# A change to a kernel

A Trainium2 kernel in raw Bass. Each change is traced through the code before it is run; then its result is given, and at the end why.

## The kernel

This version passes the check below. Parts that the changes do not touch are left out, as marked.

~~~python
from contextlib import ExitStack
import concourse.bass as bass
from concourse import mybir
F32 = mybir.dt.float32
BF16 = mybir.dt.bfloat16
F16 = mybir.dt.float16
I32 = mybir.dt.int32
ALU = mybir.AluOpType
ACT = mybir.ActivationFunctionType
AX_X = mybir.AxisListType.X
# ... lines 11 to 16 stand in the diff
SG = 4
DW = 3
CHUNK_W = 16
HBATCH = 4
HTILE = 4
# ... lines 22 to 28 left out
SETW = 33
def ceil_div(a, b):
    return (a + b - 1) // b
def gnn_program(nc, x, src, dst, typ, rel, msg_w, msg_b, upd_w, upd_b, gate_w, gate_b,
                W1l, b1l, W1r, W2l, b2l, W2r, out):
    N, D = x.shape
    E = src.shape[0]
    NREL = rel.shape[0]
    C = D // 4
    DH = D // P
    assert D == 256
    NB = ceil_div(N, P)
# ... lines 41 to 43 left out
    EFULL = E // P
    EREM = E - EFULL * P
    NG = ceil_div(NCH, GC)
    EB = ceil_div(NG * GC, P)
    RK = next(k for k in range(ceil_div(NREL, P), NREL + 1) if NREL % k == 0)
    RP = NREL // RK
# ... lines 50 to 55 left out
    SGC = SG * GC
    SGW = 8 * ceil_div(int(SGC * P * N / E) + 24, 8)
# ... lines 58 to 64 stand in the diff
    SLOPE = GC * P * N / E
    SLACK = ceil_div(3 * int(E ** 0.5) * N, E)
# ... lines 67 to 73 stand in the diff
    table_rel = nc.dram_tensor("table_relations", (NREL, RW), F32, kind="Internal").ap()
    counts = nc.dram_tensor("edge_counts", (WD * DW, P, NB, SGW), BF16, kind="Internal").ap()
    tables = [nc.dram_tensor(f"table_h{k}", (N, D), F32, kind="Internal").ap() for k in (1, 2, 3)]
    with ExitStack() as ctx:
        def sem(name):
            return ctx.enter_context(nc.semaphore(name))
        def sb(name, shape, dt=F32, scope=None):
            return (scope or ctx).enter_context(nc.sbuf_tensor(name, shape, dt))
        bank = [ctx.enter_context(nc.psum_tensor(f"bank{i}", [P, 512], F32)) for i in range(8)]
# ... lines 83 to 85 left out
        agg = arena[:, 0:DH * AGGW].rearrange("p (h n) -> p h n", h=DH)
# ... lines 87 to 89 left out
        row_w = {"block_rows": max(NB * TW, sum(pass0_w.values())), "rel_parts": RK * 3 * RW // 2, "seg_row": AGGW}
# ... lines 91 to 93 left out
        def lent_rows(name, rows=P, widths=pass0_w):
            at = sum(w for n, w in list(widths.items())[:list(widths).index(name)])
            return rows_arena[0:rows, at:at + widths[name]]
        type_idx = sb("type_idx", [P, EB * P], I32)
        src_idx = sb("src_idx", [P, EB * P], I32)
        dst_f = sb("dst_f", [P, EB * P])
        dst_local = sb("dst_local", [P, NG * GC])
        base0 = sb("base0", [P, NG])
        base_cur = sb("base_cur", [P, NG])
        base_int = sb("base_int", [1, NG], I32)
        base_step = sb("base_step", [P, 1])
# ... lines 105 to 111 stand in the diff
        ddst = sb("ddst", [P, NB])
        s_sum = sb("s_sum", [P, NB])
# ... lines 114 to 124 left out
        seg_row = lent_rows("seg_row", SETW, row_w)
        pick = sb("pick", [SETW, 2], F32, pass0)
        setup = ExitStack()
        def lent(name, rows=P):
            at = sum(w for n, w in list(arena_w.items())[:list(arena_w).index(name)])
# ... lines 130 to 231 left out
        with nc.Block() as block:
# ... lines 233 to 252 left out
            def _(act):
# ... lines 254 to 273 left out
                for i, n in enumerate(w_order):
                    act.wait_ge(s_wT, i + 1)
                    ps = turned_bank[:, :]
# ... lines 277 to 289 left out
            def _(pool):
                done = [0]
                def step(ins):
                    done[0] += 1
                    ins.then_inc(s_pool, 1)
                    pool.wait_ge(s_pool, done[0])
                pool.memset(x_rows[:, NB - 1, :], 0.0).then_inc(s_x_pad, 1)
                step(pool.memset(ident[:], 0.0))
                step(pool.affine_select(out=ident[:], in_=ident[:], compare_op=ALU.not_equal, fill=1.0,
                                        base=0, pattern=[[-1, P]], channel_multiplier=1))
                pool.memset(ones[:], 1.0).then_inc(s_const, 1)
                pool.iota(iota_b[:], pattern=[[1, P]], base=0, channel_multiplier=0,
# ... lines 302 to 308 stand in the diff
                pool.iota(least[:, 0, :], pattern=[[1, NG]], base=0, channel_multiplier=0,
                          allow_small_or_imprecise_dtypes=True).then_inc(s_const, 1)
                pool.wait_ge(s_w, 16 * n_w_dmas)
                for a, n in enumerate(("msg", "upd")):
# ... lines 313 to 319 left out
                    pool.sem_inc(s_K, 1)
# ... lines 321 to 351 left out
            def _(dve):
                done = [0]
                def step(ins):
                    done[0] += 1
                    ins.then_inc(s_v, 1)
                    dve.wait_ge(s_v, done[0])
# ... lines 358 to 375 left out
                def window_base():
# ... lines 377 to 380 left out
                    dve.sem_inc(s_first_cp, 1)
                    step(dve.tensor_scalar(least[:, 1, :], least[:, 0, :], SLOPE, -float(SLACK), ALU.mult, ALU.add))
                    step(dve.tensor_scalar(least[:, 2, :], least[:, 1, :], 2.0 * SLACK, None, ALU.add))
                    step(dve.tensor_tensor(least[:, 0, :], base0[0:1, :], least[:, 1, :], ALU.is_lt))
                    step(dve.tensor_tensor(least[:, 1, :], base0[0:1, :], least[:, 2, :], ALU.is_gt))
# ... lines 386 to 400 stand in the diff
                    step(dve.scalar_tensor_tensor(out=src_dst_key[:], in0=idx_f[:, 1, C0:C0 + NDP], scalar=float(CHUNK_W),
                                                  in1=from_first, op0=ALU.mult, op1=ALU.add))
# ... lines 403 to 520 left out
        def pass0_tiles():
            return (lent_rows("types_i", RP).bitcast(I32).rearrange("p (r e) -> p r e", r=TYPES),
                    lent_rows("types_h", RP).bitcast(F16).rearrange("p (r e) -> p r e", r=2),
                    lent_rows("type_hot", RP).bitcast(BF16).rearrange("p (r k e) -> p r k e", r=2, k=RK),
                    lent_rows("msg").rearrange("p (r c f) -> p r c f", r=2, c=GC))
        def edge_pass(k):
# ... lines 527 to 530 left out
            with ExitStack() as tmp, ExitStack() as rctx:
                def lsem(name):
                    return rctx.enter_context(nc.semaphore(f"{name}_{k}"))
# ... lines 534 to 538 left out
                s_hot_d = lsem("s_hotd")
                s_seg = lsem("s_seg")
                s_add = lsem("s_add")
                s_free = lsem("s_free")
# ... lines 543 to 568 left out
                with nc.Fori(0, rounds) as _round:
                    with nc.Block() as block:
# ... lines 571 to 615 left out
                        def _(dve):
# ... lines 617 to 620 left out
                            dve.tensor_copy(base_int[:, :], base_cur[0:1, :]).then_inc(s_base, 1)
                            if first:
                                dve.memset(types_i, 0).then_inc(s_init, 1)
                                dve.memset(msg, 0.0).then_inc(s_base, 1)
                                dve.wait_ge(s_base, 3)
                                dve.memset(msg[:, :, :, D + SETW - 1], 1.0).then_inc(s_base, 1)
                            dve.wait_ge(s_base, 4 if first else 2)
                            def type_hots(g):
                                dve.wait_ge(s_types_h, g + 1)
                                if g >= 2:
                                    dve.wait_ge(s_rel_mm, GC * (g - 1))
                                for kk in range(RK):
                                    last = dve.tensor_scalar(type_hot[:, g % 2, kk, :], types_h[:, g % 2, :],
                                                             type_id[:, kk:kk + 1], None, ALU.is_equal)
                                last.then_inc(s_type_hot, 1)
                            def window_hots(g):
# ... lines 637 to 643 stand in the diff
                            def messages(g):
                                dve.wait_ge(s_rows[g % ring], rows_full(g))
                                if g >= 2:
                                    dve.wait_ge(s_seg, g - 1)
# ... lines 648 to 652 left out
                                dve.wait_ge(s_msg, GC * g + chunks_of(g))
                                dve.sem_inc(s_free, 1)
                            def add_window(g):
                                dve.wait_ge(s_seg, g + 1)
                                if g >= 1:
                                    dve.wait_ge(s_add, g)
                                at = dve.value_load(base_int[0:1, g:g + 1], min_val=0, max_val=N - 1)
                                ps = seg_bank[g % 2][:, 0:DH * WINDOW].rearrange("p (h w) -> p h w", h=DH)
                                if first:
                                    dst_row = seg_row[:, bass.ds(at, WINDOW)]
                                    dve.tensor_tensor(dst_row, dst_row,
                                                      seg_bank[g % 2][0:SETW, DH * WINDOW:(DH + 1) * WINDOW], ALU.add)
                                dst_cols = agg[:, :, bass.ds(at, WINDOW)]
                                dve.tensor_tensor(dst_cols, dst_cols, ps, ALU.add).then_inc(s_add, 1)
# ... lines 667 to 763 left out
        def node_stage(k):
# ... lines 765 to 768 left out
            with ExitStack() as tmp:
                def lsem(name):
                    stage_sems.append(tmp.enter_context(nc.semaphore(f"{name}_n{k}")))
                    return stage_sems[-1]
# ... lines 773 to 847 left out
                        def step(ins):
                            track(ins)
                            dve.wait_ge(s_c, done[0])
# ... lines 851 to 871 left out
                                step(dve.scalar_tensor_tensor(out=vec[:, b % 2, :], in0=bias["msg"][:, :],
                                                              scalar=s_sum[:, b:b + 1], in1=ps,
                                                              op0=ALU.mult, op1=ALU.add))
# ... lines 875 to 983 left out
        def one_round_layer(k):
            first, final = k == 0, k == 3
            norm = first or final
            ring = RING0 if first else RING
# ... lines 988 to 992 left out
            groups = NG if first else G0
# ... lines 994 to 1012 stand in the diff
                return P if order[j] < NFULL else NREM
            def counts_at(slot):
# ... lines 1015 to 1018 left out
            assert all(a + 2 < t for a, t in zip(split_slot, split_step))
# ... lines 1020 to 1025 stand in the diff
            with ExitStack() as tmp:
                layer_sems = []
# ... lines 1028 to 1048 stand in the diff
                    s_types = [lsem(f"s_types{i}") for i in range(TYPES)]
                    s_types_h, s_type_hot, s_rel_mm, s_msg = (lsem(n) for n in ("s_typesh", "s_typehot", "s_relmm", "s_msg"))
# ... lines 1051 to 1054 left out
                    s_count_out = [lsem(f"s_count_out{i}") for i in range(COUNT_BUFS)]
                    s_rdeg, s_ddst, s_vT, s_vT_cp, s_o = (
# ... lines 1057 to 1062 stand in the diff
                    hT = sb(f"fhT{k}", [P, 2, D], F32, tmp)
                    parts = (lent_rows("parts", P, split_w).bitcast(BF16)
# ... lines 1065 to 1068 left out
                    s_batch = [lsem(f"s_batch{i}") for i in range(2)]
                    s_tile = [lsem(f"s_tile{i}") for i in range(ATILES)]
# ... lines 1071 to 1077 stand in the diff
                def node_tile(j):
                    return work[:, j % WORK, :]
                def tile_of(u):
# ... lines 1081 to 1084 left out
                with nc.Block() as block:
                    @block.gpsimd
# ... lines 1087 to 1093 stand in the diff
                                    out=rows[:, g % ring, c, :], out_offset=None, in_=table[:, :],
                                    in_offset=bass.IndirectOffsetOnAxis(ap=src_idx[:, col:col + 1], axis=0),
                                ).then_inc(s_rows[g % ring], 16)
                            for i, c in enumerate(pool_rel(g)):
# ... lines 1098 to 1101 left out
                                ).then_inc(s_rows[g % ring], 16)
                    @block.sync
                    def _(sp):
# ... lines 1105 to 1114 stand in the diff
                            n, b = rows_of(j), order[j]
                            sp.dma_start(h_in[0:n, j % HB, :], table[b * P:b * P + n, :]).then_inc(s_h[j % HB], 16)
# ... lines 1117 to 1138 left out
                        def load_tile(t):
                            if t >= ATILES:
                                sp.wait_ge(s_tile_used, t - ATILES + 1)
                            w, hi = t // TPW, t % TPW * HTILE
# ... lines 1143 to 1187 left out
                    def _(act):
# ... lines 1189 to 1195 stand in the diff
                                        act.copy(types_h[:, g % 2, :], types_i[:, g % TYPES, :]).then_inc(s_types_h, 1)
                            if not first:
                                for i, (b, n) in enumerate(batches_h):
                                    half = h_batch[:, i % 2, 0:n, :]
                                    if s == split_slot[i]:
                                        act.wait_ge(s_batch[i % 2], 16 * sum(batch_dmas(q) for q in range(i % 2, i + 1, 2)))
                                        act.copy(parts[:, b:b + n, 0, :], half).then_inc(s_part1, 1)
                                    if s == split_slot[i] + 1:
                                        act.wait_ge(s_rest, i + 1)
                                        act.copy(parts[:, b:b + n, 1, :], half).then_inc(s_part2, 1)
                                for j in at(s, -1):
# ... lines 1207 to 1209 left out
                                    act.copy(hT[:, j % 2, :], bank[6][:, 0:D]).then_inc(s_hT_cp, 1)
                            if first:
# ... lines 1212 to 1214 left out
                                for b in at(s, 3):
# ... lines 1216 to 1218 left out
                                    act.copy(vT[:, b % 2, :], bank[7][:, 0:D]).then_inc(s_vT_cp, 1)
# ... lines 1220 to 1223 left out
                            else:
# ... lines 1225 to 1230 stand in the diff
                        def track(ins):
                            done[0] += 1
                            ins.then_inc(s_c, 1)
                        def step(ins):
                            track(ins)
                            dve.wait_ge(s_c, done[0])
# ... lines 1237 to 1267 stand in the diff
                            if g >= 2:
                                dve.wait_ge(s_seg, g - 1)
                            for c in range(chunks_of(g)):
# ... lines 1271 to 1276 left out
                                dve.tensor_tensor(msg[:, g % 2, c, 0:D + 1], relation,
# ... lines 1278 to 1295 stand in the diff
                            dve.tensor_scalar(lo_hot[:, i % 2, :], iota_b[:, :], src_lo[:, i:i + 1], None, ALU.is_equal)
                            dve.tensor_scalar(key_hot[:, i % 2, :], iota_key[:, :], src_dst_key[:, i:i + 1], None,
                                              ALU.is_equal).then_inc(s_count_hot, 1)
                        def count_add(i):
# ... lines 1300 to 1306 left out
                            at_col = dve.value_load(chunk_at[0:1, i:i + 1], min_val=0, max_val=SGW - CHUNK_W)
# ... lines 1308 to 1315 left out
                        def split_rest(i):
# ... lines 1317 to 1319 left out
                            dve.tensor_tensor(half, half, parts[:, b:b + n, 0, :], ALU.subtract).then_inc(s_rest, 1)
                        def split_last(i):
# ... lines 1322 to 1324 left out
                            dve.tensor_tensor(parts[:, b:b + n, 2, :], h_batch[:, i % 2, 0:n, :],
# ... lines 1326 to 1332 stand in the diff
                                for h in range(DH):
                                    cols = agg[:, h, bass.ds(at_col, SGW)]
# ... lines 1335 to 1337 left out
                            dve.sem_inc(s_dense_added, 1)
# ... lines 1339 to 1343 left out
                        def clear(b):
                            dve.memset(agg[:, :, b * P:(b + 1) * P], 0.0)
                        def take(b):
                            dve.wait_ge(s_a, b + 1)
                            ps = sum_bank[b % 2][:, 0:D]
                            if first:
                                dve.wait_ge(s_ddst, b + 1)
                                dve.wait_ge(s_work[b % WORK], 16 * (b // WORK + 1))
                                if b >= 2:
                                    dve.wait_ge(s_vT, b - 1)
                                step(dve.scalar_tensor_tensor(out=vec[:, b % 2, :], in0=bias["msg"][:, :],
                                                              scalar=s_sum[:, b:b + 1], in1=ps,
                                                              op0=ALU.mult, op1=ALU.add))
                                dve.scalar_tensor_tensor(out=vec[:, b % 2, :], in0=vec[:, b % 2, :],
                                                         scalar=ddst[:, b:b + 1], in1=node_tile(b),
                                                         op0=ALU.mult, op1=ALU.add).then_inc(s_take, 1)
# ... lines 1360 to 1377 left out
                        def give(b):
# ... lines 1379 to 1381 left out
                            dve.sem_inc(s_y, 1)
# ... lines 1383 to 1388 left out
                        def normalise(b):
                            dve.wait_ge(s_std, b + 1)
                            dve.tensor_scalar(node_tile(b), node_tile(b), mv[:, b, 0:1], rstd[:, 1, b:b + 1],
                                              ALU.subtract, ALU.mult).then_inc(s_ready, 1)
                        if first:
                            for g in range(min(2, NG)):
                                type_hots(g)
                            for i in counts_at(0):
# ... lines 1397 to 1405 stand in the diff
                                if s + 2 < NG:
# ... lines 1407 to 1409 left out
                                for i in counts_at(s):
# ... lines 1411 to 1418 stand in the diff
                                for i in range(len(batches_h)):
                                    if split_slot[i] + 1 == s:
# ... lines 1421 to 1428 stand in the diff
                                for b in at(s, 2):
# ... lines 1430 to 1445 left out
                    def _(pe):
                        def relations(g):
                            pe.wait_ge(s_type_hot, g + 1)
                            for c in range(chunks_of(g)):
# ... lines 1450 to 1452 left out
                                if r >= 2:
                                    before, chunk = made[r - 2]
# ... lines 1455 to 1486 stand in the diff
                                pe.wait_ge(s_counted, i)
                            for h, (lo, hi) in enumerate(halves):
# ... lines 1489 to 1516 left out
                        def z_product(j):
                            pe.wait_ge(s_hT_cp, j + 1)
                            if j >= 1:
                                pe.wait_ge(s_take, j)
                            for h in range(DH):
                                last = pe.matmul(bank[7][:, 0:D], hT[:, j % 2, h * P:(h + 1) * P], wT[Wr][:, h, :],
                                                 start=(h == 0), stop=(h == DH - 1))
# ... lines 1524 to 1538 stand in the diff
                                pe.wait_ge(s_take, before)
                            for h in range(DH):
                                last = pe.matmul(sum_bank[j % 2][:, 0:D], agg[:, h, b * P:(b + 1) * P],
                                                 wT[Wl][:, h, :], start=(h == 0), stop=(h == DH - 1))
                            last.then_inc(s_a, 1)
                        def turn(b):
                            pe.wait_ge(s_take, b + 1)
# ... lines 1546 to 1559 left out
                        for s in range(slots):
                            if first:
                                if s < NG:
# ... lines 1563 to 1568 stand in the diff
                                    product(b)
                                for b in at(s, 3):
                                    turn(b)
# ... lines 1572 to 1581 stand in the diff
                                    if unit_slot[u] == s:
# ... lines 1583 to 1599 left out
def kernel(**inputs):
# ... lines 1601 to 1606 left out
    for name in _INS:
        a = _np.ascontiguousarray(inputs[name])
        arrays[f"in_{name}_dram"] = a
        args.append(nc.dram_tensor(f"in_{name}_dram", a.shape, _mybir.dt.from_np(a.dtype), kind="ExternalInput").ap())
# ... lines 1611 to 1614 left out
~~~

## The check

Each version is built for the chip and then run in the instruction-level simulator with its race detector on. The run must end, and the outputs must be finite and agree with the reference within bounds. A version can fail by a data race, a semaphore race, a deadlock, NaN or inf, wrong values, a read of memory that it has not written, or a refusal by the build. The simulator fills memory that was never written with NaN and refuses most reads of bytes that still belong to an earlier tile.

## Change 1, to the kernel above

~~~diff
--- before.py
+++ after.py
@@ -11,6 +11,8 @@
 P = 128
 WINDOW = 48
 GC = 4
+GW = 3
+WIDE = 128
 TYPES = 3
 POOL_REL = ((0, 1),)
 RING0, RING = 4, 4
@@ -58,7 +60,7 @@
     HH = ceil_div(NB, 2)
     TPW = ceil_div(NB, HTILE)
     assert G0 > 0 and DW * SGW <= 512 and HH * CHUNK_W <= 512 and NG + NDP <= 508
-    AGGW = NB * P + max(WINDOW, SGW)
+    AGGW = NB * P + max(WINDOW, WIDE, SGW)
     TW = D + 4
     RW = D + 2
     assert N < PAD_DST and EB <= 8 and NB <= 128
@@ -67,7 +69,7 @@
     def first_dst_at_least(g):
         return int(SLOPE * g - SLACK) - 1
     def dst_below(g):
-        return int(SLOPE * g + SLACK) + 2 + WINDOW
+        return int(SLOPE * g + SLACK) + 2 + WIDE
     def chunks_of(g):
         return min(GC, NCH - GC * g)
     table0 = nc.dram_tensor("table_scaled_x", (N, TW), F32, kind="Internal").ap()
@@ -105,7 +107,7 @@
         rounds_int = sb("rounds_int", [1, 1], I32)
         ident = sb("ident", [P, P])
         ones = sb("ones", [P, P])
-        iota_w = sb("iota_w", [P, WINDOW])
+        iota_w = sb("iota_w", [P, WIDE])
         wT = {n: sb(f"wT_{n}", [P, DH, D]) for n in ("msg", "upd", "W1l", "W1r", "W2l", "W2r")}
         bias = {n: sb(f"bias_{n}", [P, D]) for n in ("msg", "upd", "b1l", "b2l")}
         rdeg = sb("rdeg", [P, NB])
@@ -302,7 +304,7 @@
                           allow_small_or_imprecise_dtypes=True).then_inc(s_const, 1)
                 pool.iota(iota_key_f, pattern=[[1, NB * CHUNK_W]], base=0, channel_multiplier=0,
                           allow_small_or_imprecise_dtypes=True).then_inc(s_const, 1)
-                pool.iota(iota_w[:], pattern=[[1, WINDOW]], base=0, channel_multiplier=0,
+                pool.iota(iota_w[:], pattern=[[1, WIDE]], base=0, channel_multiplier=0,
                           allow_small_or_imprecise_dtypes=True).then_inc(s_const, 1)
                 pool.iota(type_id[:], pattern=[[RP, RK]], base=0, channel_multiplier=1,
                           allow_small_or_imprecise_dtypes=True).then_inc(s_const, 1)
@@ -386,15 +388,20 @@
                     step(dve.tensor_tensor(least[:, 0, :], least[:, 0, :], least[:, 1, :], ALU.add))
                     step(dve.tensor_reduce(small[0:1, 3:4], least[:, 0, :], AX_X, ALU.add))
                     local = dst_local[:, :]
-                    step(dve.tensor_tensor(local.rearrange("p (g c) -> p g c", c=GC),
-                                           dst_f[:, 0:NG * GC].rearrange("p (g c) -> p g c", c=GC),
-                                           base0[:, :].unsqueeze(2).to_broadcast([P, NG, GC]), ALU.subtract))
+                    for g0, n in ((0, NG // GW * GW), (NG // GW * GW, NG % GW)):
+                        if n:
+                            per = min(n, GW)
+                            span = slice(g0 * GC, (g0 + n) * GC)
+                            step(dve.tensor_tensor(local[:, span].rearrange("p (w c) -> p w c", c=per * GC),
+                                                   dst_f[:, span].rearrange("p (w c) -> p w c", c=per * GC),
+                                                   base0[:, g0:g0 + n:per].unsqueeze(2)
+                                                   .to_broadcast([P, n // per, per * GC]), ALU.subtract))
                     real = [(P, 0, EFULL)] + ([(EREM, EFULL, EFULL + 1)] if EREM else [])
                     for rows, c0, c1 in real:
                         if c1 > c0:
                             dve.tensor_scalar(outside[0:rows, 0, c0:c1], local[0:rows, c0:c1], 0.0, None, ALU.is_lt)
                             step(dve.tensor_scalar(outside[0:rows, 1, c0:c1], local[0:rows, c0:c1],
-                                                   float(WINDOW - 1), None, ALU.is_gt))
+                                                   float(WIDE - 1), None, ALU.is_gt))
                     step(dve.tensor_reduce(small[:, 0:1], outside[:, :, :].rearrange("p a c -> p (a c)"), AX_X, ALU.add))
                     from_first = outside[:, 0, 0:NDP]
                     step(dve.tensor_tensor(from_first, dst_f[:, C0:C0 + NDP], chunk_first[:], ALU.subtract))
@@ -637,7 +644,7 @@
                                 if g >= 2:
                                     dve.wait_ge(s_seg, g - 1)
                                 dve.tensor_tensor(hot[:, g % 2, :, :],
-                                                  iota_w[:, :].unsqueeze(1).to_broadcast([P, GC, WINDOW]),
+                                                  iota_w[:, 0:WINDOW].unsqueeze(1).to_broadcast([P, GC, WINDOW]),
                                                   dst_local[:, g * GC:(g + 1) * GC].unsqueeze(2)
                                                   .to_broadcast([P, GC, WINDOW]),
                                                   ALU.is_equal).then_inc(s_hot_d, 1)
@@ -994,19 +1001,25 @@
             units = 0 if first else WD * NB
             unit_slot = [3 + u * (groups - 3 - EARLY) // units for u in range(units)]
             added_slot = [unit_slot[NB * (w + 1) - 1] for w in range(0 if first else WD)]
-            last_group, last_dense = [], []
+            windows = ceil_div(groups, GW)
+            def last_quad(w):
+                return min(groups, GW * (w + 1)) - 1
+            TURN = 2 if first else 1
+            def turned_at(slot):
+                return [w for w in range(windows) if last_quad(w) + TURN == slot]
+            last_window, last_dense = [], []
             for b in range(NB):
-                last_group.append(max([g for g in range(groups) if first_dst_at_least(g) < P * (b + 1)
-                                       and (first or dst_below(g) > P * b)], default=-1))
+                last_window.append(max([w for w in range(windows) if first_dst_at_least(GW * w) < P * (b + 1)
+                                        and (first or dst_below(GW * w) > P * b)], default=-1))
                 last_dense.append(max([w for w in range(len(added_slot)) if
                                        first_dst_at_least(G0 + SG * DW * w) < P * (b + 1)], default=-1))
-            ready = [max(last_group[b] + 2, added_slot[last_dense[b]] + 1 if last_dense[b] >= 0 else 0) for b in range(NB)]
+            ready = [max(last_quad(last_window[b]) + TURN + 1 if last_window[b] >= 0 else 0, added_slot[last_dense[b]] + 1 if last_dense[b] >= 0 else 0) for b in range(NB)]
             order = sorted(range(NB), key=lambda b: (ready[b], b))
             start = []
             for j, b in enumerate(order):
                 start.append(max([ready[b]] + ([start[j - 1] + 1 + first] if j else []) +
                                  ([start[j - WORK] + 10] if j >= WORK and norm else [])))
-            slots = max(start[-1] + 8, groups + 2)
+            slots = max(start[-1] + 8, groups + TURN)
             def at(slot, after):
                 return [j for j in range(NB) if start[j] + after == slot]
             def rows_of(j):
@@ -1020,6 +1033,8 @@
             batches_h = [(b, min(HBATCH, NB - b)) for b in range(0, NB, HBATCH)]
             def pool_rel(g):
                 return [c for c in POOL_REL[g % len(POOL_REL)] if c < chunks_of(g)] if first else []
+            def made_edges(g):
+                return min(E, (GC * g + len(pool_rel(g))) * P), min(E, (GC * g + chunks_of(g)) * P)
             made = [(g, c) for g in range(NG) for c in range(chunks_of(g)) if c not in pool_rel(g)] if first else []
             def products(g):
                 return sum(chunks_of(i) - len(pool_rel(i)) for i in range(g))
@@ -1028,21 +1043,33 @@
                 def lsem(name):
                     layer_sems.append(tmp.enter_context(nc.semaphore(f"{name}_f{k}")))
                     return layer_sems[-1]
-                hot = sb(f"fhot{k}", [P, 2, GC, WINDOW], F32, tmp)
                 stats = sb(f"fstats{k}", [P, 2, 6], F32, tmp)
                 mv = sb(f"fmv{k}", [P, NB, 2], F32, tmp)
                 rstd = sb(f"frstd{k}", [P, 2, NB], F32, tmp)
                 work = sb(f"work{k}", [P, WORK, D], F32, tmp)
                 s_rows = [lsem(f"s_rows{i}") for i in range(ring)]
-                s_start, s_hot_d, s_seg, s_add, s_free = (lsem(n) for n in ("s_start", "s_hotd", "s_seg", "s_add", "s_free"))
+                s_start, s_hot_d, s_seg, s_add, s_free, s_evac, s_turned = (
+                    lsem(n) for n in ("s_start", "s_hotd", "s_seg", "s_add", "s_free", "s_evac", "s_turned"))
+                window_sum = dst_f[:, 0:2 * (D + 2)].rearrange("p (r f) -> p r f", r=2)
                 s_c, s_a, s_take, s_y, s_var, s_std, s_ready = (
                     lsem(n) for n in ("s_c", "s_a", "s_take", "s_y", "s_var", "s_std", "s_ready"))
                 s_work = [lsem(f"s_work{i}") for i in range(WORK)] if norm else []
                 s_store = [lsem(f"s_store{i}") for i in range(WORK)]
                 if first:
-                    rows = lent_rows("rows").rearrange("p (r c f) -> p r c f", r=ring, c=GC)
-                    rel_rows = lent_rows("rel_rows").rearrange("p (r c f) -> p r c f", r=ring, c=max(map(len, POOL_REL)))
-                    types_i, types_h, type_hot, msg = pass0_tiles()
+                    made_w = max(GC - len(i) for i in POOL_REL) * P
+                    fast_w = {"rows": ring * GC * TW, "rel_rows": ring * max(map(len, POOL_REL)) * RW,
+                              "msg": 2 * GC * (D + 2), "hot": 2 * GC * WIDE, "types_i": TYPES * made_w,
+                              "types_h": made_w, "type_hot": RK * made_w}
+                    assert sum(fast_w.values()) <= row_w["block_rows"]
+                    rows = lent_rows("rows", P, fast_w).rearrange("p (r c f) -> p r c f", r=ring, c=GC)
+                    rel_rows = (lent_rows("rel_rows", P, fast_w)
+                                .rearrange("p (r c f) -> p r c f", r=ring, c=max(map(len, POOL_REL))))
+                    msg = lent_rows("msg", P, fast_w).rearrange("p (r c f) -> p r c f", r=2, c=GC)
+                    hot = lent_rows("hot", P, fast_w).rearrange("p (r c w) -> p r c w", r=2, c=GC)
+                    types_i = lent_rows("types_i", RP, fast_w).bitcast(I32).rearrange("p (r e) -> p r e", r=TYPES)
+                    types_h = lent_rows("types_h", RP, fast_w).bitcast(F16).rearrange("p (r e) -> p r e", r=2)
+                    type_hot = (lent_rows("type_hot", RP, fast_w).bitcast(BF16)
+                                .rearrange("p (r k e) -> p r k e", r=2, k=RK))
                     vec = sb("fvec", [P, 2, D], F32, tmp)
                     vT = sb("fvT", [P, 2, D], F32, tmp)
                     degs = sb("fdegs", [P, NB], F32, tmp)
@@ -1057,6 +1084,7 @@
                         lsem(n) for n in ("s_rdeg", "s_ddst", "s_vT", "s_vTcp", "s_o"))
                 else:
                     rows = sb(f"frows{k}", [P, ring, GC, width], F32, tmp)
+                    hot = sb(f"fhot{k}", [P, 2, GC, WIDE], F32, tmp)
                     Wr, bl = ("W1r", "b1l") if k == 1 else ("W2r", "b2l")
                     HB = 2
                     h_in = sb(f"fh_in{k}", [P, HB, D], F32, tmp)
@@ -1071,7 +1099,9 @@
                     s_hT, s_hT_cp, s_z = (lsem(n) for n in ("s_hT", "s_hTcp", "s_z"))
                     s_part1, s_rest, s_part2, s_parts, s_tile_used, s_dense_added = (
                         lsem(n) for n in ("s_part1", "s_rest", "s_part2", "s_parts", "s_tile_used", "s_dense_added"))
-                seg_bank = [bank[4], bank[5]]
+                seg_bank = [bank[4], bank[4]] if first else [bank[4], bank[5]]
+                turned = bank[5][:, 0:3 * P] if first else bank[6][:, D:D + 2 * P]
+                sum_cols = D + 2 if first else D
                 sum_bank = [bank[6], bank[6]] if first else [bank[0], bank[1]]
                 def rows_full(g):
                     return 16 * sum(chunks_of(i) + len(pool_rel(i)) for i in range(g % ring, g + 1, ring))
@@ -1087,7 +1117,7 @@
                     def _(pool):
                         for g in range(groups):
                             if g >= ring:
-                                pool.wait_ge(s_free, g - ring + 1)
+                                pool.wait_ge(s_free if first else s_seg, g - ring + 1)
                             for c in range(chunks_of(g)):
                                 col = g * GC + c
                                 pool.indirect_dma_start(
@@ -1105,10 +1135,12 @@
                         def load_types(g):
                             if g >= TYPES:
                                 sp.wait_ge(s_types_h, g - TYPES + 1)
-                            n = min(GC * P, E - g * GC * P)
-                            sp.dma_start(types_i[:, g % TYPES, 0:n],
-                                         typ[g * GC * P:g * GC * P + n].rearrange("(a e) -> a e", a=1)
-                                         .to_broadcast([RP, n])).then_inc(s_types[g % TYPES], 16)
+                            lo, hi = made_edges(g)
+                            if lo == hi:
+                                return
+                            sp.dma_start(types_i[:, g % TYPES, 0:hi - lo],
+                                         typ[lo:hi].rearrange("(a e) -> a e", a=1)
+                                         .to_broadcast([RP, hi - lo])).then_inc(s_types[g % TYPES], 16)
                         def load_h(j):
                             if j >= HB:
                                 sp.wait_ge(s_hT, j - HB + 1)
@@ -1189,7 +1221,7 @@
                         for s in range(slots):
                             if first and s < NG:
                                 for g in ([0, 1, 2] if s == 0 else [s + 2]):
-                                    if g < NG:
+                                    if g < NG and made_edges(g)[0] < made_edges(g)[1]:
                                         act.wait_ge(s_types[g % TYPES], 16 * (g // TYPES + 1))
                                         if g >= 2:
                                             act.wait_ge(s_type_hot, g - 1)
@@ -1225,6 +1257,12 @@
                                 for b in at(s, 1):
                                     act.wait_ge(s_y, b + 1)
                                     act.activation(node_tile(b), node_tile(b), ACT.Relu).then_inc(s_ready, 1)
+                            for w in turned_at(s + 1):
+                                act.wait_ge(s_seg, last_quad(w) + 1)
+                                if w >= 2:
+                                    act.wait_ge(s_turned, w - 1)
+                                act.copy(window_sum[:, w % 2, 0:sum_cols],
+                                         seg_bank[w % 2][:, 0:sum_cols]).then_inc(s_evac, 1)
                     @block.vector
                     def _(dve):
                         done = [0]
@@ -1237,31 +1275,31 @@
                         if first:
                             dve.memset(types_i, 0)
                             step(dve.memset(msg, 0.0))
-                            step(dve.memset(msg[:, :, :, D + SETW - 1], 1.0))
+                            step(dve.memset(msg[:, :, :, D + 1], 1.0))
                             dve.memset(work[:], 0.0).then_inc(s_start, 1)
                         else:
                             step(dve.memset(h_in[:], 0.0))
                             step(dve.memset(h_batch, 0.0))
                             dve.memset(work[:], 0.0).then_inc(s_start, 1)
                         def type_hots(g):
-                            lo, hi = len(pool_rel(g)) * P, chunks_of(g) * P
-                            dve.wait_ge(s_types_h, g + 1)
+                            n = (chunks_of(g) - len(pool_rel(g))) * P
                             if g >= 2:
                                 dve.wait_ge(s_rel_mm, products(g - 1))
-                            if lo == hi:
+                            if n == 0:
                                 dve.sem_inc(s_type_hot, 1)
                                 return
+                            dve.wait_ge(s_types_h, g + 1)
                             for kk in range(RK):
-                                last = dve.tensor_scalar(type_hot[:, g % 2, kk, lo:hi], types_h[:, g % 2, lo:hi],
+                                last = dve.tensor_scalar(type_hot[:, g % 2, kk, 0:n], types_h[:, g % 2, 0:n],
                                                          type_id[:, kk:kk + 1], None, ALU.is_equal)
                             last.then_inc(s_type_hot, 1)
                         def window_hots(g):
                             if g >= 2:
                                 dve.wait_ge(s_seg, g - 1)
                             dve.tensor_tensor(hot[:, g % 2, :, :],
-                                              iota_w[:, :].unsqueeze(1).to_broadcast([P, GC, WINDOW]),
+                                              iota_w[:, :].unsqueeze(1).to_broadcast([P, GC, WIDE]),
                                               dst_local[:, g * GC:(g + 1) * GC].unsqueeze(2)
-                                              .to_broadcast([P, GC, WINDOW]),
+                                              .to_broadcast([P, GC, WIDE]),
                                               ALU.is_equal).then_inc(s_hot_d, 1)
                         def messages(g):
                             dve.wait_ge(s_rows[g % ring], rows_full(g))
@@ -1278,18 +1316,19 @@
                                                   rows[:, g % ring, c, 0:D + 1], ALU.mult).then_inc(s_msg, 1)
                             dve.wait_ge(s_msg, GC * g + chunks_of(g))
                             dve.sem_inc(s_free, 1)
-                        def add_window(g):
-                            at_col = dve.value_load(base_int[0:1, g:g + 1], min_val=0, max_val=N - 1)
-                            dve.wait_ge(s_seg, g + 1)
-                            if g >= 1:
-                                dve.wait_ge(s_add, g)
-                            ps = seg_bank[g % 2][:, 0:DH * WINDOW].rearrange("p (h w) -> p h w", h=DH)
+                        def add_window(w):
+                            at_col = dve.value_load(base_int[0:1, GW * w:GW * w + 1], min_val=0, max_val=N - 1)
+                            dve.wait_ge(s_turned, w + 1)
+                            if w >= 1:
+                                dve.wait_ge(s_add, w)
                             if first:
-                                dst_row = seg_row[:, bass.ds(at_col, WINDOW)]
-                                dve.tensor_tensor(dst_row, dst_row,
-                                                  seg_bank[g % 2][0:SETW, DH * WINDOW:(DH + 1) * WINDOW], ALU.add)
-                            dst_cols = agg[:, :, bass.ds(at_col, WINDOW)]
-                            dve.tensor_tensor(dst_cols, dst_cols, ps, ALU.add).then_inc(s_add, 1)
+                                dst_row = seg_row[0:2, bass.ds(at_col, WIDE)]
+                                dve.tensor_tensor(dst_row, dst_row, turned[0:2, DH * P:(DH + 1) * P], ALU.add)
+                            dst_cols = agg[:, :, bass.ds(at_col, WIDE)]
+                            dve.tensor_tensor(dst_cols, dst_cols,
+                                              turned[:, 0:DH * P].rearrange("p (h w) -> p h w", h=DH),
+                                              ALU.add).then_inc(s_add, 1)
+                            windows_now[0] = w + 1
                         def count_hots(i):
                             if i >= 2:
                                 dve.wait_ge(s_count, i - 1)
@@ -1326,7 +1365,8 @@
                                               parts[:, b:b + n, 1, :], ALU.subtract).then_inc(s_parts, 1)
                         def add_dense(w):
                             dve.wait_ge(s_tile_used, (w + 1) * TPW)
-                            dve.wait_ge(s_add, min(s_now[0], groups))
+                            if windows_now[0]:
+                                dve.wait_ge(s_add, windows_now[0])
                             for q in range(DW):
                                 g = G0 + SG * (DW * w + q)
                                 at_col = dve.value_load(base_int[0:1, g:g + 1], min_val=0, max_val=N - 1)
@@ -1397,9 +1437,8 @@
                                 count_hots(i)
                         else:
                             window_hots(0)
-                        s_now = [0]
+                        windows_now = [0]
                         for s in range(slots):
-                            s_now[0] = s + 1
                             if first:
                                 if s < NG:
                                     messages(s)
@@ -1411,8 +1450,8 @@
                                     count_add(i)
                                 for i in counts_at(s + 1):
                                     count_hots(i)
-                                if 1 <= s <= NG:
-                                    add_window(s - 1)
+                                for w in turned_at(s):
+                                    add_window(w)
                             else:
                                 if s + 1 < groups:
                                     window_hots(s + 1)
@@ -1421,8 +1460,8 @@
                                         split_rest(i)
                                     if split_slot[i] + 2 == s:
                                         split_last(i)
-                                if s < groups:
-                                    add_window(s)
+                                for w in turned_at(s):
+                                    add_window(w)
                                 if s in added_slot:
                                     add_dense(added_slot.index(s))
                             if first:
@@ -1455,32 +1494,40 @@
                                     pe.wait_ge(s_msg, GC * before + chunk + 1)
                                 for kk in range(RK):
                                     for part in range(3):
+                                        at = (c - len(pool_rel(g))) * P
                                         last = pe.matmul(bank[r % 2][:, 0:D + 1],
-                                                         type_hot[:, g % 2, kk, c * P:(c + 1) * P],
+                                                         type_hot[:, g % 2, kk, at:at + P],
                                                          rel_parts[:, kk, part, 0:D + 1],
                                                          start=(kk == 0 and part == 0),
                                                          stop=(kk == RK - 1 and part == 2))
                                 last.then_inc(s_rel_mm, 1)
                         def sums(g):
-                            n = chunks_of(g)
+                            n, w = chunks_of(g), g // GW
                             pe.wait_ge(s_hot_d, g + 1)
-                            if g >= 2:
-                                pe.wait_ge(s_add, g - 1)
+                            free_of = w if first else w - 1
+                            if g % GW == 0 and free_of >= 1:
+                                pe.wait_ge(s_evac, free_of)
                             if first:
                                 pe.wait_ge(s_msg, GC * g + n)
                             else:
                                 pe.wait_ge(s_rows[g % ring], rows_full(g))
                             data = msg[:, g % 2] if first else rows[:, g % ring]
-                            for h in range(DH + first):
-                                lo, hi = (h * P, (h + 1) * P) if h < DH else (D, D + SETW)
-                                for c in range(n):
-                                    last = pe.matmul(seg_bank[g % 2][0:hi - lo, h * WINDOW:(h + 1) * WINDOW],
-                                                     data[:, c, lo:hi], hot[:, g % 2, c, :],
-                                                     start=(c == 0), stop=(c == n - 1))
+                            for c in range(n):
+                                last = pe.matmul(seg_bank[w % 2][:, 0:sum_cols], hot[:, g % 2, c, :],
+                                                 data[:, c, 0:sum_cols], start=(g % GW == 0 and c == 0),
+                                                 stop=(g == last_quad(w) and c == n - 1))
                             last.then_inc(s_seg, 1)
-                        def free(g):
-                            pe.wait_ge(s_seg, g + 1)
-                            pe.sem_inc(s_free, 1)
+                        def turn_window(w):
+                            pe.wait_ge(s_evac, w + 1)
+                            if w >= 1:
+                                pe.wait_ge(s_add, w)
+                            for h in range(DH):
+                                last = pe.transpose(turned[:, h * P:(h + 1) * P],
+                                                    window_sum[:, w % 2, h * P:(h + 1) * P], ident[:])
+                            if first:
+                                last = pe.transpose(turned[0:2, DH * P:(DH + 1) * P],
+                                                    window_sum[:, w % 2, D:D + 2], ident[:])
+                            last.then_inc(s_turned, 1)
                         def count_product(i):
                             pe.wait_ge(s_count_hot, i + 1)
                             if i:
@@ -1524,15 +1571,15 @@
                             last.then_inc(s_z, 1)
                         def product(j):
                             b = order[j]
-                            if last_group[b] >= 0:
-                                pe.wait_ge(s_add, last_group[b] + 1)
+                            if last_window[b] >= 0:
+                                pe.wait_ge(s_add, last_window[b] + 1)
                             if last_dense[b] >= 0:
                                 pe.wait_ge(s_dense_added, last_dense[b] + 1)
                             if first:
                                 if j >= 1:
                                     pe.wait_ge(s_rdeg, j)
                                     pe.wait_ge(s_take, j)
-                                pe.matmul(bank[6][:, D:D + 2], seg_row[:, b * P:(b + 1) * P], pick[:, :],
+                                pe.matmul(bank[6][:, D:D + 2], seg_row[0:2, b * P:(b + 1) * P], ident[0:2, 0:2],
                                           start=True, stop=True)
                             before = j if first else j - 1
                             if before >= 1:
@@ -1563,6 +1610,8 @@
                                     relations(s)
                                     for i in counts_at(s):
                                         count_product(i)
+                                for w in turned_at(s):
+                                    turn_window(w)
                                 if 1 <= s <= NG:
                                     sums(s - 1)
                                 for b in at(s, 0):
@@ -1572,10 +1621,10 @@
                                 for b in at(s, 4):
                                     update(b)
                             else:
-                                if 1 <= s <= groups:
-                                    free(s - 1)
                                 for j in at(s, -1):
                                     z_turn(j)
+                                for w in turned_at(s):
+                                    turn_window(w)
                                 if s < groups:
                                     sums(s)
                                 for u in range(units):
~~~

### Trace

1. Hunks in order.
- Constants `GW = 3`, `WIDE = 128`; `AGGW` and `dst_below` use `WIDE`; `iota_w` becomes [P, 128].
- `window_base`: `dst_local` is taken relative to `base0` of every third group; the `outside` bound becomes 127.
- `edge_pass` slices `iota_w[:, 0:WINDOW]`.
- Schedule: `windows`, `last_quad`, `TURN`, `turned_at`, `last_window`, `ready`, `slots`; `made_edges`.
- New `s_evac`, `s_turned`; `window_sum` aliases `dst_f`; layer-0 tiles and `hot` are laid out by `fast_w` in `rows_arena`; `fhot` is [P, 2, 4, 128] in later layers.
- `seg_bank` is bank 4 twice (first) or 4/5; `turned` is in bank 5 (first) or `bank[6][:, 256:512]`.
- Pool waits on `s_seg` in later layers; `load_types` and `type_hots` are shortened.
- ACT evacuates window sums; the ones column of `msg` moves to D+1.
- `add_window`, `add_dense`, `sums`, `turn_window`, `product` are rewritten; `free` is removed.

2. `dst_local`. For NG = 8: (0, 6) gives per = 3, `base0[:, 0:6:3]`, 2 windows of 12 columns; (6, 2) gives per = 2, `base0[:, 6:8:2]`, one window of 8 columns. Both match `base_int[0:1, GW * w]`. Three groups span about 3·SLOPE nodes; the name `r8` suggests E/N = 8, so SLOPE = 64, which disagrees with one group fitting 48 columns. E and N are not printed, and the lines choosing `rounds` are left out, so this cannot be settled. One group within 48 allows three within 144, so 128 is not guaranteed by the printed lines.

3. Types. With `POOL_REL = ((0, 1),)`, made_w = 256; `made_edges(0)` = (256, 512). `type_hot` columns 0:256 are read at `at` = 0 and 128 for c = 2, 3. `made_edges` is empty only when `chunks_of(g)` ≤ 2, the last group; there n = 0 and DVE returns before waiting on `s_types_h`. With three chunks and a remainder, n = 128 and the memset of `types_i` or earlier loads cover the tail. Counts hold. F16 view: 256 words give 2 × 256; BF16 view: RK·256 words give 2 × RK × 256.

4. Layer 0, bank 4. NG large, TURN = 2. Window 0: `last_quad` = 2, ACT copies at s = 3 after `s_seg` ≥ 3. PE runs `sums(2)` at s = 3; at s = 4 `turn_window(0)` waits `s_evac` ≥ 1, then `sums(3)` waits `s_evac` ≥ 1 and starts a new group. The copy ends before bank 4 is rewritten. Output is 258 columns, inside one bank. `turn_window(1)` waits `s_add` ≥ 1, incremented by the second add of window 0, which follows the `seg_row` add on the in-order DVE queue. No cycle: DVE's `add_window(0)` at s = 4 needs only PE's slot-4 transposes, behind `relations(4)`, whose `type_hots(4)` comes at s = 2. Last window: `last_quad` + 2 = groups + 1 < `slots`.

5. `msg` and degree row. `msg` rows are 258 wide; `messages` writes 0:257, column 257 is set to 1.0. The transpose of `window_sum[:, ., 256:258]` yields two rows, added to `seg_row[0:2]`, and `ident[0:2, 0:2]` selects them, where `pick` took rows 0 and 32. The DVE add has one SBUF and one PSUM input, which is legal. Consecutive `seg_row` adds are separated by `wait_ge(s_add, w)`.

6. `window_sum` over `dst_f`. It needs 516 columns; `dst_f` has EB·128, so EB ≥ 5, not shown. The assertion `NG + NDP <= 508` does not fix it. The printed readers of `dst_f` lie in the setup block, earlier than the layer. `window_sum[:, w % 2]` is rewritten after `s_turned` ≥ w−1, so window 2 waits for the transposes of window 0.

7. Later layers, banks 4/5. TURN = 1. `sums(3)` (w = 1, bank 5) has free_of = 0, no wait, first use. `sums(6)` (bank 4) waits `s_evac` ≥ 1. ACT copies window 0 at s = 2 after `s_seg` ≥ 3; PE turns it at s = 3. Pool's `wait_ge(s_seg, g - 3)` is met by the last matmul of `sums(g−4)`, the reader of those rows. `add_dense` waits for all windows issued so far. Closed.

8. Later layers, bank 6. `turned = bank[6][:, 256:512]` shares the bank with `act.copy(hT[:, j % 2, :], bank[6][:, 0:D])`, which reads the output of `z_turn`. The Trainium skill, page "PSUM — Partial Sum Buffer", states that any two engines on the same bank and quadrant at once collide, on disjoint columns too and reads against reads included. Take a slot s where `at(s, -1)` holds j and `turned_at(s)` holds w. PE issues `z_turn(j)`, then `turn_window(w)`, which waits `s_evac` ≥ w+1 (ACT's slot s−1 copy) and `s_add` ≥ w. ACT's `hT` copy for j is in ACT's slot s, after that evacuation. Neither wait covers it, so PE writes 256:512 while ACT reads 0:256, all 128 partitions. DVE's `add_window(w)` read, gated by `s_turned` only, is also unordered with that copy.

9. Do such slots occur? Windows turn at slots 3, 6, 9 up to G0. Blocks start one per slot from `ready[b]`, which follows `last_window[b]`; blocks with early destinations become ready inside that range, so overlap is expected. When j falls one slot earlier, ACT's `hT` copy precedes the evacuation in queue order and `s_evac` covers it. When j falls one slot later, PE's `z_turn(j)` writes 0:256 while DVE may still read `turned`; `s_add` is waited on there only if the body of `z_turn`, which is left out, does so, and the diff does not touch it. A run of three consecutive starts hits the same-slot case.

10. Layer 0 has no such sharing: `turned` has bank 5 to itself, freed by moving both `seg_bank` entries to bank 4; bank 6 keeps its former users.

11. PE neighbours: the transposes clear written-bits in their bank only. In bank 6 the `z_turn` results do not accumulate as far as the printed `hT` copy indicates; `z_product` uses bank 7. No value fault follows.

12. Weighing. Counts, slots and values trace clean. The size of `dst_f`, the `fast_w` assertion, the larger `fhot` (4 KiB against 1.5 KiB) and the window fit cannot be settled from the printed lines. The one fault the printed lines show is the shared bank 6 in the later layers: PE's window transposes and DVE's read of `turned` are unordered with ACT's `hT` copy. It is flagged only if the detector guards by bank, since the columns are disjoint. The forecast is a PSUM bank conflict in the first later layer.

Verdict before the run: it fails with a data race (chance of passing: 38 in 100).

### Result

The version failed with a data race.

~~~text
PsumBankConflict: PSUM bank conflict (core 0): Activation READ(bank6) and the earlier PE WRITE(bank6) both use PSUM bank 6, partitions 0-31, and nothing orders them: the earlier instruction is PE instruction #7273 and engine Activation is only synchronized with PE instructions through #7271.
Prior Instruction I-31819 :  PE Matmult out=[dt.float32@bank6_set+384:[[512, 128], [1, 128]]] in=[dt.float32@ident_set:[[128, 128], [1, 128]], dt.float32@dst_f_set+386:[[896, 128], [1, 128]]] start_tensor_calc=True stop_tensor_calc=True is_transpose=True tile_size=(128, 128) tile_position=(0, 0)  update:S[s_turned_f1]++1
Current Instruction I-29387 : ACT TensorCopy wait:S[s_hT_f1]>=1 out=[dt.float32@fhT1_set:[[512, 128], [1, 256]]] in=[dt.float32@bank6_set:[[512, 128], [1, 256]]]  update:S[s_hTcp_f1]++1
~~~

## Trying a fix

Step 8 found this: PE #7273, updating `s_turned_f1`, writes bank6+384 while ACT's `fhT1` copy, ordered only through #7271, reads bank6. A repair must give `turned` its own bank: bank 5, with every window sum in bank 4 after its evacuation, as in layer 0.

~~~diff
--- before.py
+++ after.py
@@ -1100,6 +1100,6 @@
                     s_part1, s_rest, s_part2, s_parts, s_tile_used, s_dense_added = (
                         lsem(n) for n in ("s_part1", "s_rest", "s_part2", "s_parts", "s_tile_used", "s_dense_added"))
-                seg_bank = [bank[4], bank[4]] if first else [bank[4], bank[5]]
-                turned = bank[5][:, 0:3 * P] if first else bank[6][:, D:D + 2 * P]
+                seg_bank = [bank[4], bank[4]]
+                turned = bank[5][:, 0:3 * P]
                 sum_cols = D + 2 if first else D
                 sum_bank = [bank[6], bank[6]] if first else [bank[0], bank[1]]
@@ -1505,7 +1505,6 @@
                             n, w = chunks_of(g), g // GW
                             pe.wait_ge(s_hot_d, g + 1)
-                            free_of = w if first else w - 1
-                            if g % GW == 0 and free_of >= 1:
-                                pe.wait_ge(s_evac, free_of)
+                            if g % GW == 0 and w >= 1:
+                                pe.wait_ge(s_evac, w)
                             if first:
                                 pe.wait_ge(s_msg, GC * g + n)
~~~

Bank 6 returns to `z_turn` and the `hT` copy. Bank 5 is ordered by `s_turned` and `s_add`, bank 4 by `s_seg` and `s_evac`. The new wait of `sums(3 * w)` for `s_evac` ≥ w adds no cycle: `turn_window(w - 1)` already waits for that count earlier in the same PE slot. No memory is added. The remaining risk is a second fault in the later layers, in left-out lines or values; a pass is likely. Chance of passing: 84 in 100.

The patched version passed the check.

The pass confirms the two hunks together; the patched version was not run on a chip. They cure the fault in the later layers. That banks 4 and 5 have no other users there, and that bank 6 is left to `z_turn` and the `hT` copy, rests on left-out lines. "A repair must give `turned` its own bank" is too strong: waits ordering bank 6 between PE, ACT and DVE are another possible repair. The alternation of `seg_bank` is given up, but PE already waited in `turn_window(w - 1)`, so the new wait for `s_evac` blocks nothing further.

## Why change 1 failed

The Trainium skill, page "PSUM — Partial Sum Buffer", decides it: two engines on one bank and quadrant at once collide, disjoint columns included. A chip would raise `PSUM_COLLISION` and could read wrong data when the two overlap (not run). Before the change the `s_hT` wait of ACT's copy sufficed, because window sums went to banks 4 and 5 and no window transpose wrote bank 6.

The trace in hindsight. Step 8 decided it, naming the reported pair. One aside in step 8 is inexact: `add_window` is gated by `s_turned` and, for w ≥ 1, also by `s_add`; DVE raises `s_add` itself, so it orders nothing with ACT's copy and the conclusion stands.

Settled doubts: the detector reports the pair despite disjoint columns (step 12); an unordered pair occurs in layer 1, as step 9 expected; `dst_f` has row pitch 896 = 7 × 128 ≥ 516 (step 6). The build accepted the `fast_w` assertion and the larger `fhot`. The patched version keeps the 128-wide window; `s_turned_f1` in the message shows that `one_round_layer` ran on these inputs, and together with the pass this shows that the window serves them in the simulator (step 2).

Resting on guesses or left-out lines: step 2's E/N = 8 from the name `r8`, step 4's slot for `type_hots(4)`, step 5's rows of `pick`, and steps 8, 9 and 11 on the body of `z_turn`.

To carry over. When a change puts a new PSUM result into spare columns of a bank already in use, list every engine that touches that bank and check that waits, together with queue order, order each pair of accesses by two engines to the same quadrant. Disjoint columns within one bank and quadrant give no protection.
